# A change to a kernel

A Trainium2 kernel in raw Bass for eight cores. Each change is traced through the code before it is run; then its result is given, and at the end why.

## The reference

~~~python
import numpy as np
import jax
import jax.numpy as jnp
def _softmax(x, axis=-1):
    return jax.nn.softmax(x, axis=axis)
def _gelu(x):
    return jax.nn.gelu(x, approximate=True)
def _silu(x):
    return jax.nn.silu(x)
def _sigmoid(x):
    return jax.nn.sigmoid(x)
def _layernorm(x, axis=-1, eps=1e-05):
    m = jnp.mean(x, axis=axis, keepdims=True)
    v = jnp.var(x, axis=axis, keepdims=True)
    return (x - m) / jnp.sqrt(v + eps)
def _scatter_add(tgt, idx, src, axis=0):
    return tgt.at[idx].add(src)
def _segment_sum(src, seg, n):
    return jax.ops.segment_sum(src, seg, n)
kernel_name = 'mk_rec_standalone_d1_rec_r8_0b0195'
def setup_inputs(seed: int=0):
    np.random.seed(seed)
    _w = jnp.asarray
    def _rec_inputs():
        import jax
        import jax.numpy as jnp
        _rk = jax.random.key(seed)
        r_inputs = -0.000849101 + 1.0004 * jax.random.normal(jax.random.fold_in(_rk, 1), (512, 39, 16), jnp.float32)
        return r_inputs
    r_inputs = _rec_inputs()
    def _L0_rec_setup():
        import jax, jax.numpy as jnp
        import numpy as np
        B, F0, D = (256, 39, 16)
        CROSS = [128, 128, 128]
        key = jax.random.key(seed)
        k0, k1, k2, k3 = jax.random.split(key, 4)
        inputs = jax.random.normal(k0, (B, F0, D), dtype=jnp.float32)
        f0 = jax.random.normal(k1, (F0 * F0, CROSS[0]), dtype=jnp.float32) * 0.05
        f1 = jax.random.normal(k2, (CROSS[0] * F0, CROSS[1]), dtype=jnp.float32) * 0.05
        f2 = jax.random.normal(k3, (CROSS[1] * F0, CROSS[2]), dtype=jnp.float32) * 0.05
        return {'inputs': inputs, 'f0': f0, 'f1': f1, 'f2': f2}
    _L0_rec_all = _L0_rec_setup()
    _L0_rec_in = {k: v for k, v in _L0_rec_all.items() if k in ('f0', 'f1', 'f2')}
    del _L0_rec_all
    return {'r_inputs': r_inputs, 'L0_rec_f0': _L0_rec_in['f0'], 'L0_rec_f1': _L0_rec_in['f1'], 'L0_rec_f2': _L0_rec_in['f2']}
def reference(r_inputs, L0_rec_f0, L0_rec_f1, L0_rec_f2):
    import jax
    import jax.numpy as jnp
    def _L0_rec_ref(inputs, f0, f1, f2):
        import jax, jax.numpy as jnp
        import numpy as np
        B, F0, D = (256, 39, 16)
        CROSS = [128, 128, 128]
        filters = [f0, f1, f2]
        x0 = inputs
        xk = inputs
        outs = []
        for W in filters:
            b, f, d = x0.shape
            g = xk.shape[1]
            z = jnp.einsum('bfd,bgd->bfgd', x0, xk).reshape(b, f * g, d)
            cur = jnp.einsum('bpd,pm->bmd', z, W)
            outs.append(cur)
            xk = cur
        result = jnp.concatenate(outs, axis=1)
        return jnp.sum(result, axis=-1)
    y = _L0_rec_ref(r_inputs, L0_rec_f0, L0_rec_f1, L0_rec_f2)
    return y
_drawn_inputs = setup_inputs
def setup_inputs(seed=0):
    import zlib
    import numpy as np
    out = dict(_drawn_inputs(seed))
    spreads = {}
    factors = {}
    for name, (base, spread) in spreads.items():
        noise = np.random.default_rng([zlib.crc32(name.encode()), seed]).standard_normal(out[name].shape)
        drawn = base * np.exp(spread * noise) if base else spread * noise
        out[name] = jnp.asarray(drawn.astype(out[name].dtype))
    for name, factor in factors.items():
        out[name] = (out[name] * factor).astype(out[name].dtype)
    return out
~~~

## The kernel

This version passes the check below.

~~~python
from contextlib import ExitStack
import concourse.bass as bass
from concourse import mybir
ALU = mybir.AluOpType
ACT = mybir.ActivationFunctionType
F32 = mybir.dt.float32
F32R = mybir.dt.float32r
BF16 = mybir.dt.bfloat16
AX_X = mybir.AxisListType.X
NCORES = 8
BATCH, F, D, M = 512, 39, 16, 128
B = BATCH // NCORES
N = B * D
P = 128
SHIFTS = F // 2 + 1
SPT = P // F
ROWS = SPT * F
PT = -(-SHIFTS // SPT)
BW = N // 2
NB = N // BW
HEADS = 4
HW = N // HEADS
REST_ROW = 64
ROWS_HL = REST_ROW + F
SEL = F + SPT * PT - 1
W0_PARTS = [(0, 1), (1, 3), (3, 5), (5, 7)]
TILE = 128
TILES = N // TILE
BT = TILE // D
F1 = F + 1
GF = 4
PIECES = [(f, min(GF, F - f)) for f in range(0, F, GF)]
NG = len(PIECES)
HALF = GF * M // 2
S_PARTS = [[(0, F1)]] * (TILES - 1) + [[(0, 8), (8, F1)]]
CHAINS = 2
KINDS = ["svsvsvsvvv"] * (TILES - 1) + ["ssvsvsvvvv"]
STEPS = [(j, i) for j in range(TILES) for i in range(NG)]
V_STEPS = [(j, i) for j, i in STEPS if KINDS[j][i] == "v"]
S_STEPS = [(j, i) for j, i in STEPS if KINDS[j][i] != "v"]
V_AT = {step: k for k, step in enumerate(V_STEPS)}
S_AT = {step: k for k, step in enumerate(S_STEPS)}
V_OF = [[i for i in range(NG) if KINDS[j][i] == "v"] for j in range(TILES)]
S_OF = [[i for i in range(NG) if KINDS[j][i] == "s"] for j in range(TILES)]
V_OPS = [sum(PIECES[i][1] for _, i in V_STEPS[:k]) for k in range(len(V_STEPS) + 1)]
RING = 3
W2_LOADS = [(i, min(i + 2, NG)) for i in range(0, NG, 2)]
WARM, WARM_COLS = 40, 128
SHIFTED = [(0, t) for t in range(-1, PT)] + [(1, -1)]
Z1_PARTS = [(0, 2), (2, 4), (4, 6), (6, 7)]
LOADS = ["w0", "w1", "w2", "z0", "w3", "z1", "w4", "z2", "w5", "z3", "w6", "xcol", "w7", "w8", "w9"]
SHIFT_AT = {item: u for u, item in enumerate(SHIFTED)}
AHEAD = 5
NO_SHIFT = [(0, 3), (0, 4)]
SEL_PARTS = [(-1, 0), (0, 1), (1, 4)]
SEL_BY_ACT = (4, PT)
SYM_AFTER = [[], [], [0, 1, 2, 3]]
X_PARTS = [(0, SEL + N // 2), (SEL + N // 2, SEL + N)]
X1L_AT = {(1, 1): 1}
Y1_AT = {(2, 1): 1}
SUM_AT = {(j + 1, 6): j for j in range(TILES - 2)}
STORE_AT = {(j + 1, 9): j for j in range(TILES - 2)}
QUADS = 4
QUAD_F = [[10, 10, 10, 9], [8, 9, 11, 11]]
QUAD_OF = [[quad for r in range(max(counts)) for quad in range(QUADS) if r < counts[quad]] for counts in QUAD_F]
BH = B // 2
ADDS = [[(g, g - 1) for g in range(1, len(groups))] for groups in S_OF]
A_TILES = [j for j in range(TILES) if "a" in KINDS[j]]
S_MAX = [max(len(groups) for groups in S_OF[i::2]) for i in range(2)]
def added_at(j, g):
    return max(k + 1 for k, add in enumerate(ADDS[j]) if g in add)
def rows_of(t):
    return F * min(SPT, SHIFTS - SPT * t)
def cin(nc, xrows, xshift, xcols, xdiag, w0, w1, w2, y12t, y3):
    with ExitStack() as ctx:
        def sb(name, shape, dt=F32):
            return ctx.enter_context(nc.sbuf_tensor(name, shape, dt))
        def ps(name):
            return ctx.enter_context(nc.psum_tensor(name, [P, GF * M], F32))
        def sem(name):
            return ctx.enter_context(nc.semaphore(name))
        xrow = sb("xrow", [F, SEL + N])
        xhl = sb("xhl", [ROWS_HL, N], F32R)
        sel = sb("sel", [ROWS_HL, PT + 1, ROWS], F32R)
        base = sb("base", [ROWS, BW])
        z = sb("z", [ROWS, PT, N])
        w0pair = sb("w0pair", [P, PT, 2, M])
        w0sym = sb("w0sym", [ROWS, PT, M])
        w1raw = sb("w1raw", [P, F * M])
        w2raw = sb("w2raw", [P, F * M])
        w1h = sb("w1h", [P, F * M], F32R)
        w1l = sb("w1l", [P, F * M], F32R)
        x1h = sb("x1h", [P, N], F32R)
        x1l = sb("x1l", [P, N], F32R)
        xcol = sb("xcol", [P, TILES * F])
        acc = [sb(f"acc{i}", [P, CHAINS * M]) for i in range(2)]
        prod = [[sb(f"prod{i}_{g}", [P, GF * M]) for g in range(S_MAX[i])] for i in range(2)]
        first_group = sb("first_group", [P, GF * M])
        q = sb("q", [P, M])
        x2 = [sb(f"x2{i}", [P, M]) for i in range(2)]
        xd = sb("xd", [P, TILES * BT * F1])
        S = sb("S", [P, F1, B])
        y1 = sb("y1", [P, B])
        y3s = sb("y3s", [BH, 2, M])
        zeros = sb("zeros", [P, WARM_COLS], BF16)
        table = sb("table", [1, 8], BF16)
        vbank = [ps(f"vbank{i}") for i in range(RING)]
        sbank = [ps(f"sbank{i}") for i in range(RING)]
        l1bank = ps("l1bank")
        Sbank = ps("Sbank")
        Sbanks = [[l1bank if j in (0, 2) else Sbank, sbank[1]] for j in range(TILES)]
        y3bank = [l1bank, vbank[0]]
        l1out = [l1bank[:, :], Sbank[:, :]]
        shift_banks = [sbank[0], vbank[1], sbank[1], vbank[2]]
        base_bank = [vbank[0], sbank[2]]
        zeros_ready = sem("zeros_ready")
        table_ready = sem("table_ready")
        x_loaded = [sem(f"x_loaded{i}") for i in range(len(X_PARTS))]
        gap_ready = sem("gap_ready")
        head_ready = sem("head_ready")
        rest_ready = sem("rest_ready")
        sel_ready = sem("sel_ready")
        sel_act_ready = sem("sel_act_ready")
        shift_full = sem("shift_full")
        base_ready = sem("base_ready")
        w0_loaded = [sem(f"w0_loaded{i}") for i in range(len(W0_PARTS))]
        w1_loaded = [sem(f"w1_loaded{i}") for i in range(NG)]
        w2_loaded = [sem(f"w2_loaded{i}") for i in range(len(W2_LOADS))]
        z1_loaded = [sem(f"z1_loaded{i}") for i in range(len(Z1_PARTS))]
        xcol_loaded = sem("xcol_loaded")
        xd_loaded = sem("xd_loaded")
        w0sym_ready = sem("w0sym_ready")
        z_ready = sem("z_ready")
        l1_done = sem("l1_done")
        x1h_ready = sem("x1h_ready")
        x1l_ready = sem("x1l_ready")
        l1_free = sem("l1_free")
        w1h_ready = sem("w1h_ready")
        w1l_ready = sem("w1l_ready")
        v_full = sem("v_full")
        v_ops = sem("v_ops")
        s_full = sem("s_full")
        s_done = sem("s_done")
        first_sum_ready = sem("first_sum_ready")
        fold_ready = sem("fold_ready")
        last_x2_ready = sem("last_x2_ready")
        adds_done = [sem(f"adds_done{j}") for j in range(TILES)]
        q_ready = sem("q_ready")
        x2_ready = sem("x2_ready")
        S_full = sem("S_full")
        S_stored = sem("S_stored")
        y3_full = [sem(f"y3_full{quad}") for quad in range(QUADS)]
        y3_first = sem("y3_first")
        y3_summed = sem("y3_summed")
        y_stored = sem("y_stored")
        def cols(f, n):
            return slice(f * M, (f + n) * M)
        def S_in(j, part):
            f0, f1 = S_PARTS[j][part]
            return Sbanks[j][part][:, 0:BT * (f1 - f0)].rearrange("p (b f) -> p f b", f=f1 - f0)
        def load_w1(engine, i):
            f, n = PIECES[i]
            engine.dma_start(w1raw[:, cols(f, n)], w1[:, cols(f, n)]).then_inc(w1_loaded[i], 16)
        def load_z1(engine, part):
            t0, t1 = Z1_PARTS[part]
            r = rows_of(t1 - 1)
            engine.dma_start(z[0:r, t0:t1, BW:N], xshift[0:r, t0:t1, :]).then_inc(z1_loaded[part], 16)
        def shift_bank(k, t):
            return base_bank[k] if t < 0 else shift_banks[t % len(shift_banks)]
        def cols_of(k):
            return slice(k * BW, (k + 1) * BW)
        def sel_in(t0, t1):
            pitch = [SEL + N, F]
            if t0 < 0:
                return bass.AP(xrow, 0, [pitch, [0, SPT], [1, F]])
            return bass.AP(xrow, SPT * t0, [pitch, [SPT, t1 - t0], [1, SPT], [1, F]])
        def sel_out(row, t0, t1):
            if t0 < 0:
                return sel[row:row + F, 0, :].rearrange("p (s f) -> p s f", f=F)
            return sel[row:row + F, t0 + 1:t1 + 1, :].rearrange("p t (s f) -> p t s f", f=F)
        block = ctx.enter_context(nc.Block())
        @block.sync
        def _(sp):
            c0, c1 = X_PARTS[0]
            sp.dma_start(xrow[:, c0:c1], xrows[:, c0:c1]).then_inc(x_loaded[0], 16)
            for part, (t0, t1) in enumerate(W0_PARTS):
                sp.dma_start(w0pair[:, t0:t1, :, :], w0[:, t0:t1, :, :]).then_inc(w0_loaded[part], 16)
            for what in LOADS:
                if what == "xcol":
                    sp.dma_start(xcol[:, :], xcols[:, :]).then_inc(xcol_loaded, 16)
                elif what[0] == "z":
                    load_z1(sp, int(what[1]))
                else:
                    load_w1(sp, int(what[1]))
            sp.dma_start(xd[:, :], xdiag[:, :]).then_inc(xd_loaded, 16)
            for part, (i0, i1) in enumerate(W2_LOADS):
                at = slice(PIECES[i0][0] * M, sum(PIECES[i1 - 1]) * M)
                sp.dma_start(w2raw[:, at], w2[:, at]).then_inc(w2_loaded[part], 16)
            sp.wait_ge(l1_free, NB)
            sp.dma_start(y12t[0:M, :], y1[:, :]).then_inc(y_stored, 16)
            sp.wait_ge(y3_summed, QUADS - 1)
            sp.dma_start(y3[0:BH, :], y3s[:, 0, :]).then_inc(y_stored, 16)
            sp.wait_ge(S_stored, TILES - 1 + len(S_PARTS[-1]))
            sp.dma_start(y12t[M:2 * M, :], S[:, F, :]).then_inc(y_stored, 16)
            sp.wait_ge(y3_summed, 2 * (QUADS - 1))
            sp.dma_start(y3[BH:B, :], y3s[:, 1, :]).then_inc(y_stored, 16)
            sp.wait_ge(y_stored, 4 * 16)
        @block.tensor
        def _(pe):
            def shift(k, t):
                if t < 0:
                    pe.wait_ge(rest_ready, (k + 1) * HEADS // NB)
                if k == 0 and t in [a for a, _ in SEL_PARTS]:
                    pe.wait_ge(sel_ready, 2 * ([a for a, _ in SEL_PARTS].index(t) + 1))
                if (k, t) == (0, SEL_BY_ACT[0]):
                    pe.wait_ge(sel_act_ready, 2)
                if t >= len(shift_banks):
                    pe.wait_ge(z_ready, t - len(shift_banks) + 1)
                r = rows_of(max(t, 0))
                pe.matmul(shift_bank(k, t)[0:r, :], sel[:, t + 1, 0:r], xhl[:, cols_of(k)],
                          start=True, stop=True).then_inc(shift_full, 1)
            def layer1(k, t):
                r = rows_of(t)
                if k == 0 and t in [a for a, _ in W0_PARTS]:
                    pe.wait_ge(w0sym_ready, [a for a, _ in W0_PARTS].index(t) + 1)
                pe.wait_ge(z_ready, k * PT + t + 1)
                mm = pe.matmul(l1out[k], w0sym[0:r, t, :], z[0:r, t, cols_of(k)],
                               start=(t == 0), stop=(t == PT - 1))
                if t == PT - 1:
                    mm.then_inc(l1_done, 1)
            def scores(j, i):
                f, n = PIECES[i]
                if KINDS[j][i] == "v":
                    k, bank, full = V_AT[j, i], vbank, v_full
                else:
                    k, bank, full = S_AT[j, i], sbank, s_full
                if j == 0:
                    pe.wait_ge(w1l_ready, i + 1)
                if i == 0 and j * TILE % BW == 0:
                    pe.wait_ge(x1l_ready, j * TILE // BW + 1)
                if k >= RING and KINDS[j][i] == "v":
                    pe.wait_ge(v_ops, V_OPS[k - RING + 1])
                elif k >= RING:
                    pe.wait_ge(s_done, k - RING + 1)
                out = bank[k % RING][:, 0:n * M]
                at = slice(j * TILE, (j + 1) * TILE)
                h, l = x1h[:, at], x1l[:, at]
                wh, wl = w1h[:, cols(f, n)], w1l[:, cols(f, n)]
                if i % 2 == 0:
                    pe.matmul(out, h, wh, start=True, stop=False)
                    pe.matmul(out, h, wl, start=False, stop=False)
                    pe.matmul(out, l, wh, start=False, stop=True).then_inc(full, 1)
                else:
                    pe.matmul(out, l, wh, start=True, stop=False)
                    pe.matmul(out, h, wh, start=False, stop=False)
                    pe.matmul(out, h, wl, start=False, stop=True).then_inc(full, 1)
            def sum_d(j):
                if j == TILES - 1:
                    pe.wait_ge(last_x2_ready, 1)
                else:
                    pe.wait_ge(x2_ready, j + 1)
                if j == 0:
                    pe.wait_ge(xd_loaded, 16)
                if j < 2:
                    pe.wait_ge(l1_free, j + 1)
                else:
                    pe.wait_ge(S_stored, j - 1 if j < 4 else j)
                x = xd[:, j * BT * F1:(j + 1) * BT * F1].rearrange("p (b f) -> p b f", f=F1)
                for part, (f0, f1) in enumerate(S_PARTS[j]):
                    pe.matmul(Sbanks[j][part][:, 0:BT * (f1 - f0)], x2[j % 2][:, :], x[:, :, f0:f1],
                              start=True, stop=True).then_inc(S_full, 1)
            def keep_warm(bank, n):
                for _ in range(n):
                    pe.matmul(bank[:, 0:WARM_COLS], zeros[:, 0:P], zeros[:, :], start=True, stop=True)
            def fields_to_y3(half):
                for part in range(len(W2_LOADS)):
                    pe.wait_ge(w2_loaded[part], 16)
                for f in range(F):
                    if half == 0 and f == 0:
                        pe.wait_ge(S_stored, TILES // 2)
                    if half == 1 and f in [f0 for f0, _ in S_PARTS[-1]]:
                        pe.wait_ge(S_stored, TILES + [f0 for f0, _ in S_PARTS[-1]].index(f))
                    quad = QUAD_OF[half][f]
                    last = f == F - 1 - QUAD_OF[half][::-1].index(quad)
                    mm = pe.matmul(y3bank[half][BH * quad:BH * (quad + 1), 0:M], S[:, f, half * BH:(half + 1) * BH],
                                   w2raw[:, cols(f, 1)], start=(f < QUADS), stop=last)
                    if last:
                        mm.then_inc(y3_full[quad], 1)
            pe.wait_ge(zeros_ready, 1)
            keep_warm(vbank[0], WARM)
            for item in SHIFTED[:AHEAD]:
                shift(*item)
            todo = SHIFTED[AHEAD:]
            for k in range(NB):
                for t in range(PT):
                    layer1(k, t)
                    if todo and (k, t) not in NO_SHIFT:
                        shift(*todo.pop(0))
            for j, i in STEPS:
                scores(j, i)
                if (j, i) in SUM_AT:
                    sum_d(SUM_AT[j, i])
            sum_d(TILES - 2)
            fields_to_y3(0)
            pe.wait_ge(s_done, len(S_STEPS))
            sum_d(TILES - 1)
            fields_to_y3(1)
        @block.scalar
        def _(act):
            def head_w1(i):
                f, n = PIECES[i]
                act.wait_ge(w1_loaded[i], 16)
                act.activation(w1h[:, cols(f, n)], w1raw[:, cols(f, n)], ACT.Copy).then_inc(w1h_ready, 1)
            def head_x(part):
                at = slice(part * HW, (part + 1) * HW)
                act.activation(xhl[0:F, at], xrow[:, SEL + part * HW:SEL + (part + 1) * HW], ACT.Copy).then_inc(head_ready, 1)
            def copy_base():
                act.wait_ge(shift_full, SHIFT_AT[0, -1] + 1)
                act.activation(base[:, :], shift_bank(0, -1)[0:ROWS, :], ACT.Copy).then_inc(base_ready, 1)
            def head_x1(k):
                act.wait_ge(l1_done, k + 1)
                act.activation(x1h[:, cols_of(k)], l1out[k], ACT.Copy).then_inc(x1h_ready, 1)
            def store_S(j):
                for part, (f0, f1) in enumerate(S_PARTS[j]):
                    act.wait_ge(S_full, j + part + 1)
                    act.activation(S[:, f0:f1, j * BT:(j + 1) * BT], S_in(j, part), ACT.Copy).then_inc(S_stored, 1)
            def first_y3(half):
                act.wait_ge(y3_full[0], half + 1)
                act.activation(y3s[:, half, :], y3bank[half][0:BH, 0:M], ACT.Copy).then_inc(y3_first, 1)
            def wait_until_free(j, g):
                if j >= 2 and g == len(S_OF[j - 2]) - 1:
                    act.wait_ge(x2_ready, j - 1)
                elif j >= 2 and g < len(S_OF[j - 2]):
                    act.wait_ge(adds_done[j - 2], added_at(j - 2, g))
            def scale(j, i):
                k = S_AT[j, i]
                f, n = PIECES[i]
                if KINDS[j][i] == "a":
                    if A_TILES.index(j):
                        act.wait_ge(first_sum_ready, A_TILES.index(j))
                    out = first_group
                else:
                    g = S_OF[j].index(i)
                    out = prod[j % 2][g]
                    wait_until_free(j, g)
                act.wait_ge(s_full, k + 1)
                for e in range(n):
                    op = act.activation(out[:, e * M:(e + 1) * M], sbank[k % RING][:, e * M:(e + 1) * M],
                                        ACT.Copy, scale=xcol[:, j * F + f + e:j * F + f + e + 1])
                op.then_inc(s_done, 1)
            c0, c1 = X_PARTS[1]
            act.dma_start(xrow[:, c0:c1], xrows[:, c0:c1]).then_inc(x_loaded[1], 16)
            act.wait_ge(zeros_ready, 1)
            act.activation(table[:, :], zeros[0:1, 0:8], ACT.Copy).then_inc(table_ready, 1)
            act.wait_ge(gap_ready, 1)
            act.wait_ge(x_loaded[0], 16)
            head_x(0)
            head_x(1)
            act.wait_ge(gap_ready, 2)
            act.activation(sel_out(0, *SEL_BY_ACT), sel_in(*SEL_BY_ACT), ACT.Copy).then_inc(sel_act_ready, 1)
            act.activation(sel_out(REST_ROW, *SEL_BY_ACT), sel_in(*SEL_BY_ACT), ACT.Copy).then_inc(sel_act_ready, 1)
            copy_base()
            act.wait_ge(x_loaded[1], 16)
            head_x(2)
            head_x(3)
            for i in range(4):
                head_w1(i)
            head_x1(0)
            for i in range(4, NG):
                head_w1(i)
            head_x1(1)
            act.wait_ge(xcol_loaded, 16)
            for j, i in STEPS:
                if KINDS[j][i] != "v":
                    scale(j, i)
                if (j, i) in STORE_AT:
                    store_S(STORE_AT[j, i])
            store_S(TILES - 2)
            first_y3(0)
            store_S(TILES - 1)
            first_y3(1)
        @block.vector
        def _(dve):
            def rest_x(part):
                at = slice(part * HW, (part + 1) * HW)
                dve.wait_ge(head_ready, part + 1)
                dve.tensor_tensor(xhl[REST_ROW:ROWS_HL, at], xrow[:, SEL + part * HW:SEL + (part + 1) * HW], xhl[0:F, at].bitcast(F32),
                                  ALU.subtract).then_inc(rest_ready, 1)
            def products(k, t):
                r = rows_of(t)
                if k:
                    dve.wait_ge(z1_loaded[[t < t1 for _, t1 in Z1_PARTS].index(True)], 16)
                    if t == 0:
                        dve.wait_ge(shift_full, SHIFT_AT[k, -1] + 1)
                    shifted = z[0:r, t, cols_of(k)]
                    unshifted = shift_bank(k, -1)[0:r, :]
                else:
                    if t == 0:
                        dve.wait_ge(base_ready, 1)
                    dve.wait_ge(shift_full, SHIFT_AT[k, t] + 1)
                    shifted = shift_bank(k, t)[0:r, :]
                    unshifted = base[0:r, :]
                dve.tensor_tensor(z[0:r, t, cols_of(k)], shifted, unshifted, ALU.mult).then_inc(z_ready, 1)
            def rest_x1(k):
                dve.wait_ge(x1h_ready, k + 1)
                dve.tensor_tensor(x1l[:, cols_of(k)], l1out[k], x1h[:, cols_of(k)].bitcast(F32),
                                  ALU.subtract).then_inc(x1l_ready, 1)
            def sum_y1(k):
                at = slice(k * BW // D, (k + 1) * BW // D)
                dve.tensor_reduce(y1[:, at], l1out[k].rearrange("p (b d) -> p b d", d=D),
                                  AX_X, ALU.add).then_inc(l1_free, 1)
            def sum_y3(half):
                for quad in range(1, QUADS):
                    dve.wait_ge(y3_full[quad], half + 1)
                    if quad == 1:
                        dve.wait_ge(y3_first, half + 1)
                    else:
                        dve.wait_ge(y3_summed, half * (QUADS - 1) + quad - 1)
                    dve.tensor_tensor(y3s[:, half, :], y3bank[half][BH * quad:BH * (quad + 1), 0:M], y3s[:, half, :],
                                      ALU.add).then_inc(y3_summed, 1)
            def scale_and_sum(j, i):
                k = V_AT[j, i]
                f, n = PIECES[i]
                if i == V_OF[j][0] and j >= 2:
                    dve.wait_ge(x2_ready, j - 1)
                if i == V_OF[j][0] and j in A_TILES:
                    dve.wait_ge(s_done, S_AT[j, KINDS[j].index("a")] + 1)
                    dve.tensor_tensor(acc[j % 2][:, :], first_group[:, 0:HALF], first_group[:, HALF:2 * HALF],
                                      ALU.add).then_inc(first_sum_ready, 1)
                dve.wait_ge(v_full, k + 1)
                for e in range(n):
                    a = acc[j % 2][:, e % CHAINS * M:(e % CHAINS + 1) * M]
                    x = xcol[:, j * F + f + e:j * F + f + e + 1]
                    src = vbank[k % RING][:, e * M:(e + 1) * M]
                    if i == V_OF[j][0] and e < CHAINS and j not in A_TILES:
                        op = dve.tensor_scalar(a, src, x, None, ALU.mult)
                    else:
                        if i == V_OF[j][0] and e < CHAINS:
                            dve.wait_ge(first_sum_ready, A_TILES.index(j) + 1)
                        else:
                            dve.wait_ge(v_ops, V_OPS[k] + e + 1 - CHAINS)
                        op = dve.scalar_tensor_tensor(a, src, x, a, ALU.mult, ALU.add)
                    op.then_inc(v_ops, 1)
            def fold_last():
                j = TILES - 1
                dve.wait_ge(v_ops, V_OPS[V_AT[j, V_OF[j][-1]] + 1])
                dve.wait_ge(S_full, j - 1)
                dve.tensor_tensor(x2[j % 2][:, :], acc[j % 2][:, 0:M], acc[j % 2][:, M:2 * M],
                                  ALU.add).then_inc(fold_ready, 1)
                dve.wait_ge(fold_ready, 1)
                dve.wait_ge(q_ready, 1)
                dve.tensor_tensor(x2[j % 2][:, :], x2[j % 2][:, :], q[:, :], ALU.add).then_inc(last_x2_ready, 1)
            dve.memset(xhl[F // 32 * 32:REST_ROW, :].bitcast(F32), 0.0).then_inc(gap_ready, 1)
            dve.memset(sel[F // 32 * 32:REST_ROW, :, :].bitcast(F32), 0.0).then_inc(gap_ready, 1)
            dve.wait_ge(x_loaded[0], 16)
            rest_x(0)
            rest_x(1)
            products(0, 0)
            for t in range(1, 5):
                products(0, t)
            dve.wait_ge(x_loaded[1], 16)
            rest_x(2)
            rest_x(3)
            for t in range(5, PT):
                products(0, t)
            for t in range(3):
                products(1, t)
            rest_x1(0)
            for t in range(3, PT):
                products(1, t)
            sum_y1(0)
            dve.wait_ge(xcol_loaded, 16)
            for j, i in STEPS:
                if KINDS[j][i] == "v":
                    scale_and_sum(j, i)
                if (j, i) in X1L_AT:
                    rest_x1(X1L_AT[j, i])
                if (j, i) in Y1_AT:
                    sum_y1(Y1_AT[j, i])
            fold_last()
            sum_y3(0)
            sum_y3(1)
        @block.gpsimd
        def _(pool):
            def symmetrise(part):
                t0, t1 = W0_PARTS[part]
                pool.wait_ge(w0_loaded[part], 16)
                pool.tensor_tensor(w0sym[:, t0:t1, :], w0pair[0:ROWS, t0:t1, 0, :], w0pair[0:ROWS, t0:t1, 1, :],
                                   ALU.add).then_inc(w0sym_ready, 1)
            def rest_w1(i):
                f, n = PIECES[i]
                pool.wait_ge(w1h_ready, i + 1)
                pool.tensor_tensor(w1l[:, cols(f, n)], w1raw[:, cols(f, n)], w1h[:, cols(f, n)].bitcast(F32),
                                   ALU.subtract).then_inc(w1l_ready, 1)
            def add(j, k):
                into, other = ADDS[j][k]
                pool.wait_ge(s_done, S_AT[j, S_OF[j][into]] + 1)
                if k:
                    pool.wait_ge(adds_done[j], k)
                p, o = prod[j % 2][into], prod[j % 2][other]
                pool.tensor_tensor(p[:, :], o[:, :], p[:, :], ALU.add).then_inc(adds_done[j], 1)
            def fold(j):
                adds = ADDS[j]
                p = prod[j % 2][adds[-1][0]]
                pool.wait_ge(adds_done[j], len(adds))
                pool.tensor_tensor(p[:, 0:HALF], p[:, 0:HALF], p[:, HALF:2 * HALF], ALU.add).then_inc(adds_done[j], 1)
                pool.wait_ge(adds_done[j], len(adds) + 1)
                if j == TILES - 1:
                    pool.tensor_tensor(q[:, :], p[:, 0:M], p[:, M:2 * M], ALU.add).then_inc(q_ready, 1)
                    return
                pool.wait_ge(v_ops, V_OPS[V_AT[j, V_OF[j][-1]] + 1])
                pool.tensor_tensor(p[:, 0:HALF], p[:, 0:HALF], acc[j % 2][:, :], ALU.add).then_inc(adds_done[j], 1)
                if j >= 2:
                    pool.wait_ge(S_full, j - 1)
                pool.wait_ge(adds_done[j], len(adds) + 2)
                pool.tensor_tensor(x2[j % 2][:, :], p[:, 0:M], p[:, M:2 * M], ALU.add).then_inc(x2_ready, 1)
            pool.memset(zeros[:, :], 0.0).then_inc(zeros_ready, 1)
            pool.wait_ge(gap_ready, 2)
            pool.wait_ge(x_loaded[0], 16)
            pool.wait_ge(zeros_ready, 1)
            for part, (t0, t1) in enumerate(SEL_PARTS):
                if part:
                    pool.wait_ge(sel_ready, 2 * part)
                if part > 1 and SYM_AFTER[part - 1]:
                    pool.wait_ge(w0sym_ready, 1)
                pool.tensor_copy(sel_out(0, t0, t1), sel_in(t0, t1)).then_inc(sel_ready, 1)
                pool.wait_ge(sel_ready, 2 * part + 1)
                pool.tensor_copy(sel_out(REST_ROW, t0, t1), sel_in(t0, t1)).then_inc(sel_ready, 1)
                if part:
                    pool.wait_ge(sel_ready, 2 * part + 2)
                    for k in SYM_AFTER[part]:
                        symmetrise(k)
            for i in range(NG):
                rest_w1(i)
            for j in range(TILES):
                for k in range(len(ADDS[j])):
                    add(j, k)
                fold(j)
_INS = ["xrows", "xshift", "xcols", "xdiag", "w0", "w1", "w2"]
def kernel(r_inputs, L0_rec_f0, L0_rec_f1, L0_rec_f2):
    import numpy as np
    import concourse.bacc as bacc
    from concourse.bass_utils import run_bass_kernel_spmd
    x_all = np.asarray(r_inputs)
    f0 = np.asarray(L0_rec_f0).reshape(F, F, M)
    w0 = np.zeros((2, PT * SPT, F, M), f0.dtype)
    fs = np.arange(F)
    for s in range(SHIFTS):
        w0[0, s] = f0[fs, (fs + s) % F]
        if s:
            w0[1, s] = f0[(fs + s) % F, fs]
    w0 = w0.reshape(2, PT, ROWS, M).transpose(2, 1, 0, 3)
    w0 = np.concatenate([w0, np.zeros((P - ROWS, PT, 2, M), w0.dtype)])
    selects = (fs[:, None] == np.arange(SEL) % F).astype(f0.dtype)
    w1, w2 = (np.asarray(w).reshape(F, M, M).transpose(1, 0, 2).reshape(M, F * M) for w in (L0_rec_f1, L0_rec_f2))
    in_maps = []
    for core in range(NCORES):
        x = x_all[core * B:(core + 1) * B]
        rows = x.transpose(1, 0, 2).reshape(F, N)
        moved = np.zeros((ROWS, PT, BW), x.dtype)
        for s in range(SHIFTS):
            at = F * (s % SPT)
            moved[at:at + F, s // SPT, :] = np.roll(rows, -s, axis=0)[:, N - BW:]
        tiles = x.transpose(0, 2, 1).reshape(TILES, TILE, F)
        xcols = tiles.transpose(1, 0, 2).reshape(TILE, -1)
        diag = np.zeros((TILE, TILES, BT, F1), x.dtype)
        for b in range(BT):
            diag[b * D:(b + 1) * D, :, b, :F] = tiles[:, b * D:(b + 1) * D, :].transpose(1, 0, 2)
            diag[b * D:(b + 1) * D, :, b, F] = 1
        arrays = (np.concatenate([selects, rows], axis=1), moved, xcols, diag.reshape(TILE, -1), w0, w1, w2)
        in_maps.append({n: np.ascontiguousarray(a) for n, a in zip(_INS, arrays)})
    nc = bacc.Bacc("TRN2", target_bir_lowering=False)
    args = [nc.dram_tensor(n, a.shape, F32, kind="ExternalInput").ap() for n, a in in_maps[0].items()]
    y12t = nc.dram_tensor("y12t", (2 * M, B), F32, kind="ExternalOutput").ap()
    y3 = nc.dram_tensor("y3", (B, M), F32, kind="ExternalOutput").ap()
    cin(nc, *args, y12t, y3)
    r = run_bass_kernel_spmd(nc, in_maps, core_ids=list(range(NCORES)))
    out = []
    for res in r.results:
        out.append(np.concatenate([res["y12t"].T, res["y3"]], axis=1))
    return np.ascontiguousarray(np.concatenate(out, axis=0))
~~~

## The check

Each version is built for the chip and then run in the instruction-level simulator with its race detector on. The run must end, and the outputs must be finite and agree with the reference within bounds. A version can fail by a data race, a semaphore race, a deadlock, NaN or inf, wrong values, a read of memory that it has not written, or a refusal by the build. The simulator fills memory that was never written with NaN and refuses most reads of bytes that still belong to an earlier tile.

## Change 1, to the kernel above

~~~diff
--- before.py
+++ after.py
@@ -45,7 +45,7 @@
 V_OPS = [sum(PIECES[i][1] for _, i in V_STEPS[:k]) for k in range(len(V_STEPS) + 1)]
 RING = 3
 W2_LOADS = [(i, min(i + 2, NG)) for i in range(0, NG, 2)]
-WARM, WARM_COLS = 40, 128
+WARM, WARM_COLS = 33, 128
 SHIFTED = [(0, t) for t in range(-1, PT)] + [(1, -1)]
 Z1_PARTS = [(0, 2), (2, 4), (4, 6), (6, 7)]
 LOADS = ["w0", "w1", "w2", "z0", "w3", "z1", "w4", "z2", "w5", "z3", "w6", "xcol", "w7", "w8", "w9"]
@@ -54,7 +54,8 @@
 NO_SHIFT = [(0, 3), (0, 4)]
 SEL_PARTS = [(-1, 0), (0, 1), (1, 4)]
 SEL_BY_ACT = (4, PT)
-SYM_AFTER = [[], [], [0, 1, 2, 3]]
+SYM_AFTER = [[], [0], [1, 2, 3]]
+SPLIT = [(0, -1), (0, 0)]
 X_PARTS = [(0, SEL + N // 2), (SEL + N // 2, SEL + N)]
 X1L_AT = {(1, 1): 1}
 Y1_AT = {(2, 1): 1}
@@ -121,6 +122,7 @@
         rest_ready = sem("rest_ready")
         sel_ready = sem("sel_ready")
         sel_act_ready = sem("sel_act_ready")
+        half_full = sem("half_full")
         shift_full = sem("shift_full")
         base_ready = sem("base_ready")
         w0_loaded = [sem(f"w0_loaded{i}") for i in range(len(W0_PARTS))]
@@ -167,6 +169,8 @@
             engine.dma_start(z[0:r, t0:t1, BW:N], xshift[0:r, t0:t1, :]).then_inc(z1_loaded[part], 16)
         def shift_bank(k, t):
             return base_bank[k] if t < 0 else shift_banks[t % len(shift_banks)]
+        def split_bank(t, half):
+            return (Sbank if t == 0 else l1bank) if half else shift_bank(0, t)
         def cols_of(k):
             return slice(k * BW, (k + 1) * BW)
         def sel_in(t0, t1):
@@ -208,6 +212,15 @@
         @block.tensor
         def _(pe):
             def shift(k, t):
+                if (k, t) in SPLIT:
+                    pe.wait_ge(sel_ready, 2 * (SPLIT.index((k, t)) + 1))
+                    for half in range(2):
+                        at = slice(half * HW, (half + 1) * HW)
+                        if t < 0:
+                            pe.wait_ge(rest_ready, half + 1)
+                        pe.matmul(split_bank(t, half)[0:ROWS, at], sel[:, t + 1, :], xhl[:, at],
+                                  start=True, stop=True).then_inc(shift_full if half else half_full, 1)
+                    return
                 if t < 0:
                     pe.wait_ge(rest_ready, (k + 1) * HEADS // NB)
                 if k == 0 and t in [a for a, _ in SEL_PARTS]:
@@ -314,9 +327,10 @@
             def head_x(part):
                 at = slice(part * HW, (part + 1) * HW)
                 act.activation(xhl[0:F, at], xrow[:, SEL + part * HW:SEL + (part + 1) * HW], ACT.Copy).then_inc(head_ready, 1)
-            def copy_base():
-                act.wait_ge(shift_full, SHIFT_AT[0, -1] + 1)
-                act.activation(base[:, :], shift_bank(0, -1)[0:ROWS, :], ACT.Copy).then_inc(base_ready, 1)
+            def copy_half_base(half):
+                at = slice(half * HW, (half + 1) * HW)
+                act.wait_ge(shift_full if half else half_full, 1)
+                act.activation(base[:, at], split_bank(-1, half)[0:ROWS, at], ACT.Copy).then_inc(base_ready, 1)
             def head_x1(k):
                 act.wait_ge(l1_done, k + 1)
                 act.activation(x1h[:, cols_of(k)], l1out[k], ACT.Copy).then_inc(x1h_ready, 1)
@@ -358,8 +372,9 @@
             head_x(1)
             act.wait_ge(gap_ready, 2)
             act.activation(sel_out(0, *SEL_BY_ACT), sel_in(*SEL_BY_ACT), ACT.Copy).then_inc(sel_act_ready, 1)
+            copy_half_base(0)
+            copy_half_base(1)
             act.activation(sel_out(REST_ROW, *SEL_BY_ACT), sel_in(*SEL_BY_ACT), ACT.Copy).then_inc(sel_act_ready, 1)
-            copy_base()
             act.wait_ge(x_loaded[1], 16)
             head_x(2)
             head_x(3)
@@ -395,12 +410,20 @@
                     shifted = z[0:r, t, cols_of(k)]
                     unshifted = shift_bank(k, -1)[0:r, :]
                 else:
-                    if t == 0:
-                        dve.wait_ge(base_ready, 1)
                     dve.wait_ge(shift_full, SHIFT_AT[k, t] + 1)
                     shifted = shift_bank(k, t)[0:r, :]
                     unshifted = base[0:r, :]
                 dve.tensor_tensor(z[0:r, t, cols_of(k)], shifted, unshifted, ALU.mult).then_inc(z_ready, 1)
+            def half_product(half):
+                at = slice(half * HW, (half + 1) * HW)
+                dve.wait_ge(base_ready, half + 1)
+                if half:
+                    dve.wait_ge(shift_full, SHIFT_AT[0, 0] + 1)
+                else:
+                    dve.wait_ge(half_full, 2)
+                op = dve.tensor_tensor(z[0:ROWS, 0, at], split_bank(0, half)[0:ROWS, at], base[0:ROWS, at], ALU.mult)
+                if half:
+                    op.then_inc(z_ready, 1)
             def rest_x1(k):
                 dve.wait_ge(x1h_ready, k + 1)
                 dve.tensor_tensor(x1l[:, cols_of(k)], l1out[k], x1h[:, cols_of(k)].bitcast(F32),
@@ -455,7 +478,8 @@
             dve.wait_ge(x_loaded[0], 16)
             rest_x(0)
             rest_x(1)
-            products(0, 0)
+            half_product(0)
+            half_product(1)
             for t in range(1, 5):
                 products(0, t)
             dve.wait_ge(x_loaded[1], 16)
~~~

### Trace

1. The hunks in order.
 - `WARM` goes from 40 to 33: fewer warm-up matmuls into `vbank[0]`.
 - `SYM_AFTER` becomes `[[], [0], [1, 2, 3]]`, which moves `symmetrise(0)` on the Pool queue and touches `w0sym_ready`. `SPLIT` is a new list.
 - A semaphore `half_full` is added.
 - `split_bank(t, half)` gives the two halves of one shift different banks: `vbank[0]`/`l1bank` for t=-1, `sbank[0]`/`Sbank` for t=0.
 - PE `shift` gets a branch that issues two 256-column matmuls.
 - ACT `copy_base` becomes two `copy_half_base` calls, placed between the two selector copies.
 - DVE `products` loses the `base_ready` wait, and `half_product` replaces `products(0, 0)`.

2. Constants: N=1024, BW=512, HW=256, PT=7, ROWS=117, ROWS_HL=103, NB=2, HEADS=4, SEL=59. `SHIFTED` is (0,-1), (0,0) to (0,6), (1,-1). `AHEAD` 5 issues (0,-1) to (0,3) before layer 1. `shift_banks` are sbank0, vbank1, sbank1, vbank2, and `base_bank` is vbank0, sbank2.

3. `WARM`: `keep_warm(vbank[0], 33)` still follows `zeros_ready` 1. It writes columns 0:128 of vbank0, and the next write there is another PE matmul with `start=True`. MATMULs start and complete in program order, as the Trainium skill's TensorE page says, so the shorter loop changes time only.

4. Pool loop by hand.
 - Part 0: copies raise `sel_ready` to 1 and 2.
 - Part 1: waits for 2, copies to 3, waits for 3, copies to 4, waits for 4, then `symmetrise(0)` waits for `w0_loaded[0]` and raises `w0sym_ready` to 1.
 - Part 2: `SYM_AFTER[1]` is non-empty, so `pool.wait_ge(w0sym_ready, 1)` runs and is met by that increment. Copies give 5 and 6, then symmetrise 1, 2, 3 raise it to 4.
 
 Could the selector copies of part 2 now be stuck? `w0_loaded[0]` comes from an SP DMA that SP issues with no wait in front of it. PE waits for `w0sym_ready` at t = 0, 1, 3, 5 with values 1 to 4, which match the parts in order. This hunk holds.

5. PE (0,-1): `sel_ready` 2; half 0 waits for `rest_ready` 1 and writes vbank0[0:117, 0:256], raising `half_full` to 1. Half 1 waits for `rest_ready` 2 and writes l1bank[0:117, 256:512], raising `shift_full` to 1. (0,0): `sel_ready` 4, half 0 to sbank0 with `half_full` 2, half 1 to Sbank with `shift_full` 2. The totals of `shift_full` stay one per item, so (0,1) gives 3 and (1,-1) gives 9, matching `SHIFT_AT[...] + 1`. Item (1,-1) is not in `SPLIT` and keeps its wait of 4.

6. Are all 103 rows of `xhl[:, 0:256]` written before half 0 reads them? `rest_x(0)` waits for `head_ready` 1 and writes rows 64:103. `head_x(0)` writes rows 0:39 after `gap_ready` 1, whose memset covered rows 32:64. The chain memset, ACT, DVE, PE reaches `rest_ready` 1. Half 1 has the same chain with 2. The t=0 matmuls have no `rest_ready` wait, but stand behind both waits on PE. `sel[:, 0, :]` has rows 0:39 and 64:103 from Pool at `sel_ready` 2, and the gap rows from the memset that Pool awaited through `gap_ready` 2. `sel[:, 1, :]` is covered by 4. The slice width 117 equals the old `r`, since `rows_of(0)` is 117.

7. Legality: each output is 256 fp32 inside one 2 KiB bank, with 128 or fewer partitions. Does a `start=True` on half a bank erase a neighbour? Each of the four banks holds only one live half at that time, and the flag clears bits, not data. No matmul accumulates there until layer 1 begins with its own `start=True`.

8. ACT: `copy_half_base(0)` waits for `half_full` 1 and reads vbank0[0:117, 0:256]; `copy_half_base(1)` waits for `shift_full` 1 and reads l1bank columns 256:512. Both write disjoint columns of `base`. Is PE writing the same bank meanwhile? During the first copy PE writes l1bank, sbank0 or Sbank, then vbank1 and later ones; vbank0 is next written by `scores(0, 1)`. That call stands behind layer 1 and thus `z_ready`, which descends from `base_ready` 2. Bank separation holds.

9. Circular wait? ACT now waits for the shifts before it makes the REST_ROW selector copy. The shifts for -1 and 0 need `sel_ready` 4 and `rest_ready` 2. Those need only Pool's copies, `head_ready` 2 (issued earlier on ACT) and DVE's `rest_x`. `sel_act_ready` 2 is needed first by shift (0,4), popped after `layer1(0, 0)`. DVE's `rest_x(2)` needs `head_x(2)`, which follows both half copies on ACT. DVE's earlier products need shifts up to t=4. Shift (0,4) needs ACT's second selector copy and `z_ready` 1, and neither needs `rest_x(2)`. No cycle appears.

10. l1bank is now scratch before it is l1out[0]. `layer1(0, 0)` waits for `z_ready` 1. That increment is on `half_product(1)`, which waited for `base_ready` 2, the completion of ACT's l1bank read. So the overwrite is ordered. Sbank: `half_product(1)` itself reads it, and `layer1(1, 0)` waits for `z_ready` 8.

11. `half_product(0)` waits for `base_ready` 1 and `half_full` 2, reads sbank0[0:117, 0:256] and base[:, 0:256], and carries no increment. Can `z_ready` 1 fire before its write or its read is finished? Two later accesses rest on it: PE's `layer1(0, 0)` reading z[0:117, 0, 0:256], and shift (0,4) rewriting sbank0. The Trainium skill describes VectorE's queue as strict FIFO, with the next op's start held until the eight-stage pipe empties. Its PSUM page adds that engine-attached updates fire on instruction completion. Its warning about the pipe flush concerns a same-engine reader with no semaphore, and here `half_product(1)` does not read what half 0 wrote. The later op's completion therefore stands for both.

12. Operand rules for the half products: one PSUM input, one SBUF input, output in SBUF, all at partition 0. The VectorE limit of one PSUM tensor input is met, and no instruction there has two SBUF inputs in different quadrants.

13. The removed `base_ready` wait inside `products`: k=0 now runs only for t = 1 to 6, all after `half_product(1)` waited for 2 on the same engine. `base[0:r, :]` is complete by then. First trip t=1 waits for `shift_full` 3 and gives `z_ready` 2; middle t=4 waits for 6 and gives 5; last t=6 waits for 8 and gives 7. k=1 then gives 8 to 14, as `k * PT + t + 1` expects.

14. Semaphore uniqueness: `half_full` is raised only by PE, `base_ready` only by ACT, `z_ready` only by DVE. Each is raised in queue order, with no clear, so no wait has two possible sources.

15. Weighing: counts, banks, selectors and the engine order all close. The riskiest access is `layer1(0, 0)` overwriting l1bank after ACT's half copy, closed by `dve.wait_ge(base_ready, half + 1)` before the op that raises `z_ready`. Next comes the uncounted half product, closed by VectorE's FIFO completion. The forecast is a pass.

Verdict before the run: it passes the check (chance of passing: 93 in 100).

### Result

The version passed the check. It also gave the right result on a Trainium2 chip.

## Why change 1 passed

A near version failed with a data race:

~~~text
PsumBankConflict: PSUM bank conflict (core 0): Activation READ(vbank0) and the earlier PE WRITE(vbank0) both use PSUM bank 0, partitions 0-31, and nothing orders them: the earlier instruction is PE instruction #35 and engine Activation is only synchronized with PE instructions through #34.
Prior Instruction I-127 :  PE Matmult wait:S[rest_ready]>=2 out=[dt.float32@vbank0_set+256:[[512, 117], [1, 256]]] in=[dt.float32r@xhl_set+256:[[1024, 103], [1, 256]], dt.float32r@sel_set:[[936, 103], [1, 117]]] start_tensor_calc=True stop_tensor_calc=True tile_size=(128, 128) tile_position=(0, 0)  update:S[shift_full]++1
[cut]
~~~

From that version to this one:

~~~diff
--- before.py
+++ after.py
@@ -170,4 +170,6 @@
         def shift_bank(k, t):
             return base_bank[k] if t < 0 else shift_banks[t % len(shift_banks)]
+        def split_bank(t, half):
+            return (Sbank if t == 0 else l1bank) if half else shift_bank(0, t)
         def cols_of(k):
             return slice(k * BW, (k + 1) * BW)
@@ -217,5 +219,5 @@
                         if t < 0:
                             pe.wait_ge(rest_ready, half + 1)
-                        pe.matmul(shift_bank(k, t)[0:ROWS, at], sel[:, t + 1, :], xhl[:, at],
+                        pe.matmul(split_bank(t, half)[0:ROWS, at], sel[:, t + 1, :], xhl[:, at],
                                   start=True, stop=True).then_inc(shift_full if half else half_full, 1)
                     return
@@ -329,5 +331,5 @@
                 at = slice(half * HW, (half + 1) * HW)
                 act.wait_ge(shift_full if half else half_full, 1)
-                act.activation(base[:, at], shift_bank(0, -1)[0:ROWS, at], ACT.Copy).then_inc(base_ready, 1)
+                act.activation(base[:, at], split_bank(-1, half)[0:ROWS, at], ACT.Copy).then_inc(base_ready, 1)
             def head_x1(k):
                 act.wait_ge(l1_done, k + 1)
@@ -420,5 +422,5 @@
                 else:
                     dve.wait_ge(half_full, 2)
-                op = dve.tensor_tensor(z[0:ROWS, 0, at], shift_bank(0, 0)[0:ROWS, at], base[0:ROWS, at], ALU.mult)
+                op = dve.tensor_tensor(z[0:ROWS, 0, at], split_bank(0, half)[0:ROWS, at], base[0:ROWS, at], ALU.mult)
                 if half:
                     op.then_inc(z_ready, 1)
~~~

The weak place is a reader of half 0 running while PE computes half 1. In the near version both halves of shift (0,-1) went to `shift_bank(0, -1)`, which is vbank0. ACT's first copy waits only for `half_full` 1. With `WARM` 33 that is PE instruction #34, and #35 is the half-1 matmul in the message, at vbank0 column 256, raising `shift_full`. The columns are disjoint and the bank is the same. The rule, from the PSUM page and the message, is that two engines may not touch one bank in the same quadrant unordered.

`split_bank` moves half 1 to l1bank for t=-1 and to Sbank for t=0. PE's next write of vbank0 is then `scores(0, 1)`, behind `z_ready`. The t=0 pair had the same shape on sbank0: `half_product(0)` waits for `half_full` 2 while half 1 was written there. The message does not name that pair, so a second conflict there is only likely.

The borrowed banks are returned in order. `layer1(0, 0)` waits for `z_ready` 1, raised by `half_product(1)` after `base_ready` 2, and `layer1(1, 0)` waits for `z_ready` 8. The version passed the check and was right on the chip.

The trace in hindsight. Step 8 decided it: it asked whether PE writes the bank ACT is reading and followed vbank0 to `scores(0, 1)`. Step 10 closed the reuse of l1bank and Sbank.

Step 11 is false in "with the next op's start held until the eight-stage pipe empties". The VectorE page says a next op that is not held starts earlier, and both half products start their inputs and output in quadrant 0, so by its model the second is not held. What remains is the strict FIFO queue and the update on completion. That the second op's completion covers the first is partly inference. The detector accepted it, and the chip run gave right values.

To carry over. When one PSUM result is split so that a reader on another engine starts after the first half, check that the second half's matmul writes another bank or other quadrants, and that each borrowed bank's next writer waits for its last reader.
